# A change to a kernel

A Trainium2 kernel in raw Bass. Each change is traced through the code before it is run; then its result is given, and at the end why.

## The inputs

The reference program's inputs, by name, type and shape:

~~~text
r_dense: float32 [512, 13]
r_indices: int32 [26, 512]
L0_rec_emb_tables: float32 [26, 12500, 128]
L0_rec_bw0: float32 [13, 512]
L0_rec_bb0: float32 [512]
L0_rec_bw1: float32 [512, 256]
L0_rec_bb1: float32 [256]
L0_rec_bw2: float32 [256, 128]
L0_rec_bb2: float32 [128]
L0_rec_tw0: float32 [479, 1024]
L0_rec_tb0: float32 [1024]
L0_rec_tw1: float32 [1024, 1024]
L0_rec_tb1: float32 [1024]
L0_rec_tw2: float32 [1024, 512]
L0_rec_tb2: float32 [512]
L0_rec_tw3: float32 [512, 256]
L0_rec_tb3: float32 [256]
L0_rec_tw4: float32 [256, 1]
L0_rec_tb4: float32 [1]
~~~

## The kernel

This version passes the check below. Lines that stand in the diff are not repeated here, as marked.

~~~python
from contextlib import ExitStack
import concourse.bass as bass
from concourse import mybir
ALU = mybir.AluOpType
ACT = mybir.ActivationFunctionType
F32 = mybir.dt.float32
F32R = mybir.dt.float32r
I32 = mybir.dt.int32
U32 = mybir.dt.uint32
# ... lines 10 to 48 stand in the diff
        def sem(name):
            return ctx.enter_context(nc.semaphore(name))
        place = [(nc.sbuf_base + 31) // 32 * 32]
        def at(name, shape, dt, offset):
            return nc.alloc_sbuf_tensor_at(name, shape, dt, offset=offset)
        def new(name, shape, dt=F32):
            size = 4
            for n in shape[1:]:
                size *= n
            offset = place[0]
            place[0] += (size + 31) // 32 * 32
            return at(name, shape, dt, offset), offset
        def parts(name, shape):
# ... lines 62 to 84 stand in the diff
        w5, _ = new("w5", [P, n4])
        b5, _ = new("b5", [P, 1])
# ... lines 87 to 100 stand in the diff
        idx_i = at("idx_i", [n_tab, B], I32, zs_at)
        idx_n = at("idx_n", [n_tab, B], F32, zs_at + 4 * B)
        idx_f = at("idx_f", [n_tab, B], F32, zs_at + 8 * B)
        early = [w3_at]
        def new_early(name, shape, dt=F32):
            size = 4
            for n in shape[1:]:
                size *= n
            early[0] += (size + 31) // 32 * 32
            return at(name, shape, dt, early[0] - (size + 31) // 32 * 32)
        bot0 = new_early("bot0", [P, U0 // P, B])
        bot1 = new_early("bot1", [P, U1 // P, B])
        bw0s = new_early("bw0s", [n_dense, U0])
        bw1s = new_early("bw1s", [P, U0 // P, U1])
        bw2s = new_early("bw2s", [P, U1 // P, emb])
        den = new_early("den", [P, CHUNKS * n_dense])
        denT = new_early("denT", [n_dense, B])
        brow = new_early("brow", [7, P])
        bcol = new_early("bcol", [P, 7])
        b0 = new_early("b0", [P, n1])
        xh = new_early("x_hi", [P, B], F32R)
        xl = new_early("x_lo", [P, B], F32R)
        assert early[0] <= w3_at + 2 * 4 * K2 * n3
        feat_ps = [ctx.enter_context(nc.psum_tensor(f"feat_ps{i}", [P, BANK], F32)) for i in range(2)]
# ... lines 125 to 130 stand in the diff
        idx_in, den_in, bias_in, bot_w_in = sem("idx_in"), sem("den_in"), sem("bias_in"), sem("bot_w_in")
        prow_in, b0_in, tail_in = sem("prow_in"), sem("b0_in"), sem("tail_in")
        w_in = [sem(f"w_in{i}") for i in range(9)]
# ... lines 134 to 164 stand in the diff
        @block.gpsimd
        def _(pool):
            pool.memset(ident[:, :], 0.0).then_inc(ident_step, 1)
# ... lines 168 to 197 stand in the diff
            sp.dma_start(brow[4:6, :], bb1.rearrange("(m p) -> m p", p=P)).then_inc(bias_in, DMA)
            sp.dma_start(brow[6:7, :], bb2.rearrange("(m p) -> m p", p=P)).then_inc(bias_in, DMA)
            sp.dma_start(bw1s[:, :, :], bw1.rearrange("(k p) n -> p k n", p=P)).then_inc(bot_w_in, DMA)
# ... lines 201 to 207 stand in the diff
            sp.dma_start(w4raw[:, :, :], tw3.rearrange("(k p) n -> p k n", p=P)).then_inc(w_in[W4], DMA)
            sp.dma_start(b1[:, :], tb1.partition_broadcast(P)).then_inc(tail_in, DMA)
            sp.dma_start(b2[:, :], tb2.partition_broadcast(P)).then_inc(tail_in, DMA)
            sp.dma_start(b3[:, :], tb3.partition_broadcast(P)).then_inc(tail_in, DMA)
            sp.dma_start(w5[:, :], tw4.rearrange("n o -> (n o)").partition_broadcast(P)).then_inc(tail_in, DMA)
            sp.dma_start(b5[:, :], tb4.partition_broadcast(P)).then_inc(tail_in, DMA)
            for c in range(CHUNKS):
                sp.wait_ge(sum_read[0], c + 1)
                sp.wait_ge(sum_read[1], c + 1)
                stage = (sums, xpart)[c % 2]
                sp.dma_start(xpart_dram[c * P * n1:(c + 1) * P * n1].rearrange("(p n) -> p n", p=P), stage[:, :]).then_inc(xp_stored[c % 2], DMA)
            w3_rows = tw2.rearrange("(k p) n -> p k n", p=P)
            for i in range(2):
                sp.dma_start(w3raw[:, 4 * i:4 * i + 4, :], w3_rows[:, 4 * i:4 * i + 4, :]).then_inc(w_in[W3A + i], DMA)
            sp.wait_ge(xp_stored[0], DMA * (CHUNKS // 2))
            sp.wait_ge(xp_stored[1], DMA * (CHUNKS // 2))
            sp.dma_start(xpart[:, :], xpart_dram[0:P * n1].rearrange("(p n) -> p n", p=P)).then_inc(xp_loaded, DMA)
            def pairs_through_dram(start, copied, stored):
                flat = gram_dram[bass.ds(start, GRAM)]
                by_row = flat[0:NF * JW * P].rearrange("(i j b) -> i j b", i=NF, j=JW)
                skewed = flat.rearrange("(i j b) -> i j b", i=NF, j=JW + 1)
                sp.wait_ge(gram_even, copied)
                sp.wait_ge(gram_odd, copied)
                sp.dma_start(by_row[:, JA:NF, :], zs[32:32 + NF, 0:NF - JA, :]).then_inc(gram_stored, DMA)
# ... lines 232 to 249 stand in the diff
                gram_at = sp.snap((c + 1) * GRAM)
                sp.wait_ge(sum_read[0], shared)
                sp.wait_ge(sum_read[1], shared)
                sp.dma_start(xpart[:, :], xpart_dram[bass.ds(xpart_at, P * n1)].rearrange("(p n) -> p n", p=P)).then_inc(xp_loaded, DMA)
                pairs_through_dram(gram_at, copied, stored)
            sp.wait_ge(prob_done, 1)
            sp.dma_start(out.rearrange("(p c) o -> p (c o)", c=CHUNKS), prob[:, :]).then_inc(out_done, DMA)
            sp.wait_ge(out_done, DMA)
        @block.scalar
        def _(act):
            def cut(i):
                act.wait_ge(w_in[i], 3 * DMA if i == W1 else DMA)
# ... lines 262 to 331 stand in the diff
        def _(dve):
# ... lines 333 to 372 stand in the diff
                dve.tensor_copy(logit[:, bass.ds(c, 1)], dotc[:, :]).then_inc(logit_done, 1)
            steps = [0]
            def link(ins):
                steps[0] += 1
                ins.then_inc(chain, 1)
                dve.wait_ge(chain, steps[0])
            dve.wait_ge(idx_in, 2 * DMA)
            link(dve.tensor_scalar(idx_n[:, :], idx_i[:, :], 0.0, float(vocab), ALU.is_lt, ALU.mult))
            link(dve.tensor_tensor(idx_f[:, :], idx_n[:, :], idx_i[:, :], ALU.add))
            link(dve.tensor_scalar(idx_n[:, :], idx_f[:, :], 0.0, float(vocab - 1), ALU.max, ALU.min))
            link(dve.tensor_scalar(idx_f[:, :], idx_n[:, :], tbase[:, 0:1], None, ALU.add))
            dve.wait_ge(early_turned, 1)
            dve.tensor_copy(rows[:, :], turn_ps[0][:, 0:CHUNKS * n_tab]).then_inc(turn_lo[0], 1)
# ... lines 386 to 399 stand in the diff
                if c >= 2:
# ... lines 401 to 459 stand in the diff
            def product(dst, left, right, first, last):
                pe.matmul(dst, left[0], right[0], start=first, stop=False)
# ... lines 462 to 554 stand in the diff
            for c in range(CHUNKS):
                t = pe.transpose(turn_ps[0][:, c * n_tab:(c + 1) * n_tab], by_chunk[:, c, :], ident[0:n_tab, 0:n_tab])
            t.then_inc(early_turned, 1)
            pe.wait_ge(den_in, DMA)
            for c in range(CHUNKS):
                t = pe.transpose(turn_ps[1][0:n_dense, c * P:(c + 1) * P], den[:, c * n_dense:(c + 1) * n_dense],
# ... lines 561 to 607 stand in the diff
def kernel(**inputs):
    import numpy as np
    import concourse.bacc as bacc
    from concourse.bass_utils import run_bass_kernel_spmd
    nc = bacc.Bacc("TRN2", target_bir_lowering=False, num_devices=1)
    arrays, args = {}, []
    def give(name, a):
        arrays[name] = a
        args.append(nc.dram_tensor(name, a.shape, mybir.dt.from_np(a.dtype), kind="ExternalInput").ap())
    for name in _INS:
        give(f"in_{name}", np.ascontiguousarray(inputs[name]))
    n_tab, vocab, emb = inputs["L0_rec_emb_tables"].shape
    give("pair_row", np.array(pair_rows(n_tab + 1, emb), np.uint32))
    give("table_base", (np.arange(n_tab, dtype=np.float32) * vocab).reshape(n_tab, 1))
    batch = inputs["r_dense"].shape[0]
    args.append(nc.dram_tensor("out_0", (batch, 1), F32, kind="ExternalOutput").ap())
    dlrm_program(nc, *args)
    r = run_bass_kernel_spmd(nc, [arrays], core_ids=[0])
    return r.results[0]["out_0"]
~~~

## The check

Each version is built for the chip and then run in the instruction-level simulator with its race detector on. The run must end, and the outputs must be finite and agree with the reference within bounds. A version can fail by a data race, a semaphore race, a deadlock, NaN or inf, wrong values, a read of memory that it has not written, or a refusal by the build. The simulator fills memory that was never written with NaN and refuses most reads of bytes that still belong to an earlier tile.

## Change 1, to the kernel above

~~~diff
--- before.py
+++ after.py
@@ -10,39 +10,29 @@
 P = 128
 BANK = 512
 GROUPS = (4, 3, 3, 3) * 2
-SLOTS = 4
 DMA = 16
 def pair_rows(n_feat, first_row):
-    table = [[first_row] * 3 for _ in range(P)]
     def row(i, j):
         a, b = min(i, j % n_feat), max(i, j % n_feat)
         return first_row + a * n_feat - a * (a + 1) // 2 + b - a - 1
-    for q in range(4):
-        for i in range(n_feat):
-            for t in range(3):
-                table[32 * q + i][t] = row(i, i + 1 + 3 * q + t)
-    for t in range(3):
-        for r in range(5):
-            table[n_feat + r][t] = row(5 * t + r, 5 * t + r + 13)
-        for r in range(4):
-            table[32 + n_feat + r][t] = row(15 + 4 * t + r, 15 + 4 * t + r + 13)
-    return table
+    near = [[row(i, i + 1 + 3 * q + t) for t in range(3)] for i in range(n_feat) for q in range(4)]
+    far = [[row(n_feat // 3 * t + r, n_feat // 3 * t + r + 13) for t in range(3)] for r in range(n_feat // 3)]
+    return near + far
 def dlrm_program(nc, dense, indices, tables, bw0, bb0, bw1, bb1, bw2, bb2,
                  tw0, tb0, tw1, tb1, tw2, tb2, tw3, tb3, tw4, tb4, pair_row, table_base, out):
     B, n_dense = dense.shape
     n_tab, vocab, emb = tables.shape
     CHUNKS = B // P
     NF = n_tab + 1
-    FS = NF + 1
     n1, n2, n3, n4 = tw0.shape[1], tw1.shape[1], tw2.shape[1], tw3.shape[1]
     U0, U1 = bw0.shape[1], bw1.shape[1]
     K1, K2, K3 = n1 // P, n2 // P, n3 // P
     NG = len(GROUPS)
     FIRST = [sum(GROUPS[:g]) for g in range(NG)]
-    SLOT0 = [sum(GROUPS[:s]) for s in range(SLOTS)]
     ZS = 16
     ZR = P // ZS
     JA = 14
+    PK = NF * (NF - 1) // 2 // 3
     JW = NF + 13
     assert (emb, NF, n1, n2, n3, n4) == (P, 27, 1024, 1024, 512, 256) and sum(GROUPS) == n_tab
     with ExitStack() as ctx:
@@ -62,23 +52,25 @@
             hi, hi_at = new(name + "_hi", shape, F32R)
             lo, lo_at = new(name + "_lo", shape, F32R)
             return hi, lo, at(name + "_raw", shape, F32, lo_at), hi_at, lo_at
-        w1h, w1l, w1raw, _, _ = parts("w1", [P, 3, n1])
+        w1h, w1l, w1raw, _, _ = parts("w1", [PK, 3, n1])
         w2h, w2l, w2raw, _, _ = parts("w2", [P, K1, n2])
         w3h, w3l, w3raw, w3_at, _ = parts("w3", [P, K2, n3])
         w4h, w4l, w4raw, _, _ = parts("w4", [P, K3, n4])
-        fh, _ = new("feat_hi", [P, P, FS], F32R)
-        fl, _ = new("feat_lo", [P, P, FS], F32R)
-        rh, _ = new("pair_hi", [P, 3, P], F32R)
-        rl, _ = new("pair_lo", [P, 3, P], F32R)
+        feat, _ = new("feat", [P, P, NF])
+        rh, _ = new("pair_hi", [PK, 3, P], F32R)
+        rl, _ = new("pair_lo", [PK, 3, P], F32R)
         rraw = rl[:, :, :].bitcast(F32)
         h1h, h1_at = new("h1_hi", [P, K1, P], F32R)
         h1l, h1l_at = new("h1_lo", [P, K1, P], F32R)
         h2h, _ = new("h2_hi", [P, K2, P], F32R)
         h2l, _ = new("h2_lo", [P, K2, P], F32R)
-        gat, _ = new("gathered", [P, sum(GROUPS[:SLOTS]), emb])
+        h3h, _ = new("h3_hi", [P, K3, P], F32R)
+        h3l, _ = new("h3_lo", [P, K3, P], F32R)
+        gat, _ = new("gathered", [P, n_tab, emb])
         zs, zs_at = new("gram", [P, JA, P])
         xpart, _ = new("xpart", [P, n1])
         sums, _ = new("sums", [P, n1])
+        sums3, _ = new("sums3", [P, n3])
         b1, _ = new("b1", [P, n2])
         b2, _ = new("b2", [P, n3])
         b3, _ = new("b3", [P, n4])
@@ -87,14 +79,12 @@
         xT, _ = new("xT", [P, B])
         ident, _ = new("ident", [P, P])
         rows, _ = new("rows", [P, CHUNKS * n_tab], U32)
-        prow, _ = new("prow", [P, 3], U32)
+        prow, _ = new("prow", [PK, 3], U32)
         tbase, _ = new("tbase", [n_tab, 1])
         dotc, _ = new("dotc", [P, 1])
         logit, _ = new("logit", [P, CHUNKS])
         prob, _ = new("prob", [P, CHUNKS])
         assert place[0] <= nc.sbuf_usable_end, place[0] - nc.sbuf_usable_end
-        h3h = at("h3_hi", [P, K3, P], F32R, h1_at)
-        h3l = at("h3_lo", [P, K3, P], F32R, h1l_at)
         w0h = at("w0_hi", [P, n1], F32R, h1_at)
         w0l = at("w0_lo", [P, n1], F32R, h1l_at)
         w0raw = at("w0_raw", [P, n1], F32, h1l_at)
@@ -125,6 +115,7 @@
         gram_ps = [ctx.enter_context(nc.psum_tensor(f"gram_ps{i}", [P, BANK], F32)) for i in range(2)]
         sum_ps = [ctx.enter_context(nc.psum_tensor(f"sum_ps{i}", [P, BANK], F32)) for i in range(2)]
         turn_ps = [ctx.enter_context(nc.psum_tensor(f"turn_ps{i}", [P, BANK], F32)) for i in range(2)]
+        early_ps = [sum_ps[0], sum_ps[1], gram_ps[0], gram_ps[1]]
         GRAM = NF * (JW + 1) * P
         gram_dram = nc.dram_tensor("gram_dram", (CHUNKS * GRAM,), F32, kind="Internal").ap()
         xpart_dram = nc.dram_tensor("xpart_dram", (CHUNKS * P * n1,), F32, kind="Internal").ap()
@@ -134,31 +125,33 @@
         w_hi, w_lo = sem("w_hi"), sem("w_lo")
         ident_step, ident_ready = sem("ident_step"), sem("ident_ready")
         chain = sem("vector_chain")
-        cleared = sem("cleared")
         early_turned, bcol_ready = sem("early_turned"), sem("bcol_ready")
-        bot_full, bot_read = sem("bot_full"), sem("bot_read")
-        x_hi, x_lo = sem("x_hi_ready"), sem("x_lo_ready")
+        bot_full = sem("bot_full")
+        bot_act, bot_dve = sem("bot_read_scalar"), sem("bot_read_vector")
+        x_hi, x_raw, x_lo = sem("x_hi_ready"), sem("x_ready"), sem("x_lo_ready")
         xp_full = sem("xp_full")
         xp_stored = [sem(f"xp_stored{i}") for i in range(2)]
         xp_loaded = sem("xp_loaded")
-        slot_loaded = [sem(f"slot_loaded{s}") for s in range(SLOTS)]
+        loaded = [sem(f"group_loaded{g}") for g in range(NG)]
         turned = sem("features_turned")
-        feat_hi, feat_lo = sem("feat_hi_ready"), sem("feat_lo_ready")
+        feat_x, feat_even, feat_odd = sem("feat_x"), sem("feat_even"), sem("feat_odd")
         gram_done = sem("gram_done")
         gram_even, gram_odd = sem("gram_even"), sem("gram_odd")
         gram_stored, pair_loaded = sem("gram_stored"), sem("pair_loaded")
         pair_hi, pair_lo = sem("pair_hi_ready"), sem("pair_lo_ready")
         sum_full = [sem(f"sum_full{i}") for i in range(2)]
+        third_full, fourth_full = sem("third_full"), sem("fourth_full")
         sum_read = [sem(f"sum_read{i}") for i in range(2)]
+        third_read, fourth_read = sem("third_read"), sem("fourth_read")
         turn_full = [sem(f"turn_full{i}") for i in range(2)]
         turn_hi = [sem(f"turn_hi{i}") for i in range(2)]
         turn_lo = [sem(f"turn_lo{i}") for i in range(2)]
         dot_done, logit_done, prob_done, out_done = (
             sem("dot_done"), sem("logit_done"), sem("prob_done"), sem("out_done"))
-        W0, W2A, W1, W3A, W4 = 0, 1, 5, 6, 8
+        W0, W1, W2A, W3A, W4 = 0, 1, 2, 6, 8
         piece = [(w0h[:, :], w0l[:, :], w0raw[:, :])]
+        piece += [(w1h[:, :, :], w1l[:, :, :], w1raw[:, :, :])]
         piece += [(w2h[:, 2 * i:2 * i + 2, :], w2l[:, 2 * i:2 * i + 2, :], w2raw[:, 2 * i:2 * i + 2, :]) for i in range(4)]
-        piece += [(w1h[:, :, :], w1l[:, :, :], w1raw[:, :, :])]
         piece += [(w3h[:, 4 * i:4 * i + 4, :], w3l[:, 4 * i:4 * i + 4, :], w3raw[:, 4 * i:4 * i + 4, :]) for i in range(2)]
         piece += [(w4h[:, :, :], w4l[:, :, :], w4raw[:, :, :])]
         block = ctx.enter_context(nc.Block())
@@ -168,30 +161,29 @@
             pool.wait_ge(ident_step, 1)
             pool.affine_select(out=ident[:, :], in_=ident[:, :], compare_op=ALU.not_equal, fill=1.0,
                                base=0, pattern=[[-1, P]], channel_multiplier=1).then_inc(ident_ready, 1)
+            pool.wait_ge(prow_in, DMA)
+            for t in range(3):
+                pool.indirect_dma_start(
+                    out=w1raw[:, t, :], out_offset=None, in_=tw0,
+                    in_offset=bass.IndirectOffsetOnAxis(ap=prow[:, t:t + 1], axis=0),
+                ).then_inc(w_in[W1], DMA)
             pool.wait_ge(turn_lo[0], 1)
             all_rows = tables.rearrange("t v e -> (t v) e")
             for c in range(CHUNKS):
                 for g, size in enumerate(GROUPS):
-                    s, fill = g % SLOTS, NG // SLOTS * c + g // SLOTS
-                    if fill > 0:
-                        pool.wait_ge(turned, NG * c + g - SLOTS + 1)
-                    for k in range(size):
-                        col = c * n_tab + FIRST[g] + k
+                    if c > 0:
+                        pool.wait_ge(turned, NG * (c - 1) + g + 1)
+                    for k in range(FIRST[g], FIRST[g] + size):
+                        col = c * n_tab + k
                         pool.indirect_dma_start(
-                            out=gat[:, SLOT0[s] + k, :], out_offset=None, in_=all_rows,
+                            out=gat[:, k, :], out_offset=None, in_=all_rows,
                             in_offset=bass.IndirectOffsetOnAxis(ap=rows[:, col:col + 1], axis=0),
-                        ).then_inc(slot_loaded[s], DMA)
-                if c == 0:
-                    pool.wait_ge(prow_in, DMA)
-                    for t in range(3):
-                        pool.indirect_dma_start(
-                            out=w1raw[:, t, :], out_offset=None, in_=tw0,
-                            in_offset=bass.IndirectOffsetOnAxis(ap=prow[:, t:t + 1], axis=0),
-                        ).then_inc(w_in[W1], DMA)
+                        ).then_inc(loaded[g], DMA)
         @block.sync
         def _(sp):
             sp.dma_start(idx_i[:, :], indices).then_inc(idx_in, DMA)
             sp.dma_start(tbase[:, :], table_base).then_inc(idx_in, DMA)
+            sp.dma_start(prow[:, :], pair_row).then_inc(prow_in, DMA)
             sp.dma_start(den[:, :], dense.rearrange("(p c) k -> p (c k)", c=CHUNKS)).then_inc(den_in, DMA)
             sp.dma_start(bw0s[:, :], bw0).then_inc(bot_w_in, DMA)
             sp.dma_start(brow[0:4, :], bb0.rearrange("(m p) -> m p", p=P)).then_inc(bias_in, DMA)
@@ -201,7 +193,6 @@
             sp.dma_start(bw2s[:, :, :], bw2.rearrange("(k p) n -> p k n", p=P)).then_inc(bot_w_in, DMA)
             sp.dma_start(w0raw[:, :], tw0[0:P, :]).then_inc(w_in[W0], DMA)
             sp.dma_start(b0[:, :], tb0.partition_broadcast(P)).then_inc(b0_in, DMA)
-            sp.dma_start(prow[:, :], pair_row).then_inc(prow_in, DMA)
             w2_rows = tw1.rearrange("(k p) n -> p k n", p=P)
             for i in range(4):
                 sp.dma_start(w2raw[:, 2 * i:2 * i + 2, :], w2_rows[:, 2 * i:2 * i + 2, :]).then_inc(w_in[W2A + i], DMA)
@@ -232,18 +223,13 @@
                 sp.dma_start(by_row[0:13, 1:JA, :], zs[0:13, 1:JA, :]).then_inc(gram_stored, DMA)
                 sp.dma_start(by_row[14:NF, NF:JW, :], zs[14:NF, 0:13, :]).then_inc(gram_stored, DMA)
                 sp.wait_ge(gram_stored, stored)
-                for q in range(4):
-                    sp.dma_start(rraw[32 * q:32 * q + NF, :, :],
-                                 skewed[:, 1 + 3 * q:4 + 3 * q, :]).then_inc(pair_loaded, DMA)
-                far = skewed[:, 13, :]
-                sp.dma_start(rraw[NF:NF + 5, :, :],
-                             far[0:15, :].rearrange("(t r) b -> r t b", t=3)).then_inc(pair_loaded, DMA)
-                sp.dma_start(rraw[32 + NF:32 + NF + 4, :, :],
-                             far[15:NF, :].rearrange("(t r) b -> r t b", t=3)).then_inc(pair_loaded, DMA)
-            sp.wait_ge(cleared, 3)
+                sp.dma_start(rraw[0:4 * NF, :, :].rearrange("p t b -> p (t b)"),
+                             skewed[:, 1:13, :].rearrange("i (q t) b -> i q (t b)", q=4)).then_inc(pair_loaded, DMA)
+                sp.dma_start(rraw[4 * NF:PK, :, :],
+                             skewed[:, 13, :].rearrange("(t r) b -> r t b", t=3)).then_inc(pair_loaded, DMA)
             pairs_through_dram(0, ZR, 3 * DMA)
             with sp.Fori(0, CHUNKS - 1) as c:
-                shared = sp.snap(3 * c + CHUNKS + 1)
+                shared = sp.snap(2 * c + CHUNKS + 1)
                 copied = sp.snap(ZR * c + 2 * ZR)
                 stored = sp.snap(3 * DMA * c + 6 * DMA)
                 xpart_at = sp.snap((c + 1) * (P * n1))
@@ -262,70 +248,71 @@
                 act.activation(piece[i][0], piece[i][2], ACT.Copy).then_inc(w_hi, 1)
             def bottom_feature(c):
                 act.wait_ge(gram_done, ZR * c)
-                act.activation(fh[:, :, 0], xT[:, bass.ds(c * P, P)], ACT.Copy).then_inc(feat_hi, 1)
+                act.activation(feat[:, :, 0], xT[:, bass.ds(c * P, P)], ACT.Copy).then_inc(feat_x, 1)
             def features(c, g):
                 n = GROUPS[g]
                 act.wait_ge(turned, NG * c + g + 1)
-                act.activation(fh[:, :, 1 + FIRST[g]:1 + FIRST[g] + n],
-                               feat_ps[g % 2][:, 0:n * P].rearrange("p (f b) -> p b f", f=n),
-                               ACT.Copy).then_inc(feat_hi, 1)
+                act.activation(feat[:, :, 1 + FIRST[g]:1 + FIRST[g] + n],
+                               feat_ps[0][:, 0:n * P].rearrange("p (f b) -> p b f", f=n),
+                               ACT.Copy).then_inc(feat_even, 1)
             def gram_out(c):
                 act.wait_ge(gram_stored, 3 * DMA * c)
                 for r in range(0, ZR, 2):
                     act.wait_ge(gram_done, ZR * c + r + 1)
-                    table = gram_ps[0][0:NF, 0:ZS * FS].rearrange("p (s j) -> p j s", s=ZS)
+                    table = gram_ps[0][0:NF, 0:ZS * NF].rearrange("p (s j) -> p j s", s=ZS)
                     act.activation(zs[0:NF, 0:JA, r * ZS:(r + 1) * ZS], table[:, 0:JA, :],
                                    ACT.Copy).then_inc(gram_even, 1)
                     act.activation(zs[32:32 + NF, 0:NF - JA, r * ZS:(r + 1) * ZS], table[:, JA:NF, :],
                                    ACT.Copy).then_inc(gram_even, 1)
             def pairs(c):
-                act.wait_ge(pair_loaded, 6 * DMA * (c + 1))
+                act.wait_ge(pair_loaded, 2 * DMA * (c + 1))
                 act.activation(rh[:, :, :], rraw[:, :, :], ACT.Copy).then_inc(pair_hi, 1)
             def relu_hi(dst, half, count):
                 act.wait_ge(turn_full[half], count)
                 act.activation(dst, turn_ps[half][:, :].rearrange("p (k b) -> p k b", b=P),
                                ACT.Relu).then_inc(turn_hi[half], 1)
+            def bottom_relu(n, dst):
+                act.wait_ge(bot_full, n + 1)
+                act.activation(dst, early_ps[n % 4][:, :], ACT.Relu, bias=bcol[:, n:n + 1]).then_inc(bot_act, 1)
             act.wait_ge(bcol_ready, 1)
-            for n in range(7):
-                act.wait_ge(bot_full, n + 1)
-                dst = bot0[:, n, :] if n < 4 else bot1[:, n - 4, :] if n < 6 else xT[:, :]
-                act.activation(dst, sum_ps[n % 2][:, :], ACT.Relu, bias=bcol[:, n:n + 1]).then_inc(bot_read, 1)
-            act.wait_ge(bot_read, 7)
-            act.activation(xh[:, :], xT[:, :], ACT.Copy).then_inc(x_hi, 1)
+            bottom_relu(0, bot0[:, 0, :])
+            bottom_relu(2, bot0[:, 2, :])
             cut(W0)
-            act.wait_ge(cleared, 3)
-            act.activation(fh[:, :, 0], xT[:, 0:P], ACT.Copy).then_inc(feat_hi, 1)
-            for g in range(NG):
-                features(0, g)
-                if 2 <= g < 6:
-                    cut(W2A + g - 2)
+            cut(W1)
+            bottom_relu(4, bot1[:, 0, :])
+            features(0, 0)
+            cut(W2A)
+            act.wait_ge(bot_full, 7)
+            act.activation(xh[:, :], early_ps[2][:, :], ACT.Relu, bias=bcol[:, 6:7]).then_inc(x_hi, 1)
+            features(0, 2)
+            act.wait_ge(x_raw, 1)
+            act.activation(feat[:, :, 0], xT[:, 0:P], ACT.Copy).then_inc(feat_x, 1)
+            cut(W2A + 1)
+            features(0, 4)
+            cut(W2A + 2)
+            cut(W2A + 3)
+            features(0, 6)
             gram_out(0)
-            for i in (W1, W3A, W3A + 1, W4):
+            for i in (W3A, W3A + 1, W4):
                 cut(i)
             pairs(0)
+            relu_hi(h1h[:, 0:4, :], 0, 1)
+            relu_hi(h1h[:, 4:8, :], 1, 1)
+            def second_out(c):
+                relu_hi(h2h[:, 0:4, :], 0, 2 * c + 2)
+                relu_hi(h2h[:, 4:8, :], 1, 3 * c + 2)
             with act.Fori(0, CHUNKS - 1) as c:
                 bottom_feature(c + 1)
-                features(c + 1, 0)
-                features(c + 1, 1)
-                relu_hi(h1h[:, 0:4, :], 0, 3 * c + 1)
-                features(c + 1, 2)
-                features(c + 1, 3)
-                relu_hi(h1h[:, 4:8, :], 1, 2 * c + 1)
-                features(c + 1, 4)
-                features(c + 1, 5)
-                relu_hi(h2h[:, 0:4, :], 0, 3 * c + 2)
-                features(c + 1, 6)
-                features(c + 1, 7)
-                relu_hi(h2h[:, 4:8, :], 1, 2 * c + 2)
+                for g in range(0, NG, 2):
+                    features(c + 1, g)
                 gram_out(c + 1)
-                relu_hi(h3h[:, :, :], 0, 3 * c + 3)
+                second_out(c)
                 pairs(c + 1)
-            c = CHUNKS - 1
-            relu_hi(h1h[:, 0:4, :], 0, 3 * c + 1)
-            relu_hi(h1h[:, 4:8, :], 1, 2 * c + 1)
-            relu_hi(h2h[:, 0:4, :], 0, 3 * c + 2)
-            relu_hi(h2h[:, 4:8, :], 1, 2 * c + 2)
-            relu_hi(h3h[:, :, :], 0, 3 * c + 3)
+                relu_hi(h3h[:, :, :], 1, 3 * c + 3)
+                relu_hi(h1h[:, 0:4, :], 0, 2 * c + 3)
+                relu_hi(h1h[:, 4:8, :], 1, 3 * c + 4)
+            second_out(CHUNKS - 1)
+            relu_hi(h3h[:, :, :], 1, 3 * CHUNKS)
             act.wait_ge(logit_done, CHUNKS)
             act.activation(prob[:, :], logit[:, :], ACT.Sigmoid, bias=b5[:, 0:1]).then_inc(prob_done, 1)
         @block.vector
@@ -333,40 +320,39 @@
             def cut(i):
                 dve.wait_ge(w_hi, i + 1)
                 dve.tensor_tensor(piece[i][1], piece[i][2], piece[i][0].bitcast(F32), ALU.subtract).then_inc(w_lo, 1)
-            def bottom_feature(c):
-                dve.wait_ge(feat_hi, (NG + 1) * c + 1)
-                dve.tensor_tensor(fl[:, :, 0], xT[:, bass.ds(c * P, P)], fh[:, :, 0].bitcast(F32),
-                                  ALU.subtract).then_inc(feat_lo, 1)
             def features(c, g):
                 n = GROUPS[g]
-                dve.wait_ge(feat_hi, (NG + 1) * c + g + 2)
-                cols = slice(1 + FIRST[g], 1 + FIRST[g] + n)
-                dve.tensor_tensor(fl[:, :, cols], feat_ps[g % 2][:, 0:n * P].rearrange("p (f b) -> p b f", f=n),
-                                  fh[:, :, cols].bitcast(F32), ALU.subtract).then_inc(feat_lo, 1)
+                dve.wait_ge(turned, NG * c + g + 1)
+                dve.tensor_copy(feat[:, :, 1 + FIRST[g]:1 + FIRST[g] + n],
+                                feat_ps[1][:, 0:n * P].rearrange("p (f b) -> p b f", f=n)).then_inc(feat_odd, 1)
             def gram_out(c):
                 dve.wait_ge(gram_stored, 3 * DMA * c)
                 for r in range(1, ZR, 2):
                     dve.wait_ge(gram_done, ZR * c + r + 1)
-                    table = gram_ps[1][0:NF, 0:ZS * FS].rearrange("p (s j) -> p j s", s=ZS)
+                    table = gram_ps[1][0:NF, 0:ZS * NF].rearrange("p (s j) -> p j s", s=ZS)
                     dve.tensor_copy(zs[0:NF, 0:JA, r * ZS:(r + 1) * ZS], table[:, 0:JA, :]).then_inc(gram_odd, 1)
                     dve.tensor_copy(zs[32:32 + NF, 0:NF - JA, r * ZS:(r + 1) * ZS],
                                     table[:, JA:NF, :]).then_inc(gram_odd, 1)
             def pairs(c):
                 dve.wait_ge(pair_hi, c + 1)
                 dve.tensor_tensor(rl[:, :, :], rraw[:, :, :], rh[:, :, :].bitcast(F32), ALU.subtract).then_inc(pair_lo, 1)
-            def add_bias(half, count, width, bias):
+            def add_bias(half, count, bias):
                 dve.wait_ge(sum_full[half], count)
-                dve.tensor_tensor(sums[:, half * BANK:half * BANK + width], sum_ps[half][:, 0:width], bias,
+                dve.tensor_tensor(sums[:, half * BANK:(half + 1) * BANK], sum_ps[half][:, :], bias,
                                   ALU.add).then_inc(sum_read[half], 1)
             def relu_lo(dst, hi, half, count):
                 dve.wait_ge(turn_hi[half], count)
                 dve.scalar_tensor_tensor(out=dst, in0=turn_ps[half][:, :].rearrange("p (k b) -> p k b", b=P),
                                          scalar=0.0, in1=hi.bitcast(F32), op0=ALU.max,
                                          op1=ALU.subtract).then_inc(turn_lo[half], 1)
+            def third_sums(c):
+                dve.wait_ge(third_full, c + 1)
+                dve.tensor_tensor(sums3[:, :], gram_ps[0][:, :], b2[:, :], ALU.add).then_inc(third_read, 1)
             def last_layer(c):
-                add_bias(1, 3 * c + 3, n4, b3[:, :])
-                dve.wait_ge(sum_read[1], CHUNKS + 3 * c + 3)
-                dve.scalar_tensor_tensor(out=sums[:, BANK + n4:BANK + 2 * n4], in0=sums[:, BANK:BANK + n4], scalar=0.0,
+                dve.wait_ge(fourth_full, c + 1)
+                dve.tensor_tensor(sums3[:, 0:n4], gram_ps[1][:, 0:n4], b3[:, :], ALU.add).then_inc(fourth_read, 1)
+                dve.wait_ge(fourth_read, c + 1)
+                dve.scalar_tensor_tensor(out=sums3[:, n4:2 * n4], in0=sums3[:, 0:n4], scalar=0.0,
                                          in1=w5[:, :], op0=ALU.max, op1=ALU.mult,
                                          accum_out=dotc[:, :]).then_inc(dot_done, 1)
                 dve.wait_ge(dot_done, c + 1)
@@ -386,14 +372,22 @@
             dve.wait_ge(early_turned, 2)
             dve.tensor_copy(denT[:, :], turn_ps[1][0:n_dense, :]).then_inc(turn_lo[1], 1)
             dve.wait_ge(early_turned, 3)
-            dve.tensor_copy(bcol[:, :], gram_ps[0][:, 0:7]).then_inc(bcol_ready, 1)
-            dve.memset(fh[:, :, NF].bitcast(F32), 0.0).then_inc(cleared, 1)
-            dve.memset(fl[:, :, NF].bitcast(F32), 0.0).then_inc(cleared, 1)
-            dve.memset(rraw[:, :, :], 0.0).then_inc(cleared, 1)
+            dve.tensor_copy(bcol[:, :], feat_ps[0][:, 0:7]).then_inc(bcol_ready, 1)
+            dve.wait_ge(bcol_ready, 1)
+            def bottom_relu(n, dst):
+                dve.wait_ge(bot_full, n + 1)
+                return dve.tensor_scalar(dst, early_ps[n % 4][:, :], bcol[:, n:n + 1], 0.0, ALU.add, ALU.max)
+            bottom_relu(1, bot0[:, 1, :]).then_inc(bot_dve, 1)
+            bottom_relu(3, bot0[:, 3, :]).then_inc(bot_dve, 1)
+            cut(W0)
+            cut(W1)
+            bottom_relu(5, bot1[:, 1, :]).then_inc(bot_dve, 1)
+            features(0, 1)
+            cut(W2A)
+            bottom_relu(6, xT[:, :]).then_inc(x_raw, 1)
+            dve.wait_ge(x_raw, 1)
             dve.wait_ge(x_hi, 1)
             dve.tensor_tensor(xl[:, :], xT[:, :], xh[:, :].bitcast(F32), ALU.subtract).then_inc(x_lo, 1)
-            cut(W0)
-            bottom_feature(0)
             dve.wait_ge(b0_in, DMA)
             def share(c):
                 stage = (sums, xpart)[c % 2]
@@ -401,59 +395,52 @@
                     dve.wait_ge(xp_stored[c % 2], DMA * (c // 2))
                 for half in range(2):
                     dve.wait_ge(xp_full, 2 * c + half + 1)
-                    dve.tensor_tensor(stage[:, half * BANK:(half + 1) * BANK], sum_ps[half][:, :],
+                    dve.tensor_tensor(stage[:, half * BANK:(half + 1) * BANK], early_ps[(2 * c + half) % 4][:, :],
                                       b0[:, half * BANK:(half + 1) * BANK], ALU.add).then_inc(sum_read[half], 1)
-            features(0, 0)
             share(0)
-            features(0, 1)
+            features(0, 3)
             share(1)
-            features(0, 2)
+            cut(W2A + 1)
+            features(0, 5)
             share(2)
             share(3)
-            for g in range(3, NG):
-                cut(W2A + g - 3) if g < 7 else None
-                features(0, g)
+            cut(W2A + 2)
+            features(0, 7)
             gram_out(0)
-            for i in (W1, W3A, W3A + 1, W4):
+            for i in (W2A + 3, W3A, W3A + 1, W4):
                 cut(i)
             pairs(0)
             dve.wait_ge(tail_in, 5 * DMA)
+            def first_sums(c):
+                dve.wait_ge(xp_loaded, DMA * (c + 1))
+                add_bias(0, 2 * c + 1, xpart[:, 0:BANK])
+            first_sums(0)
+            add_bias(1, 1, xpart[:, BANK:2 * BANK])
+            relu_lo(h1l[:, 0:4, :], h1h[:, 0:4, :], 0, 1)
+            relu_lo(h1l[:, 4:8, :], h1h[:, 4:8, :], 1, 1)
+            def second_out(c):
+                relu_lo(h2l[:, 0:4, :], h2h[:, 0:4, :], 0, 2 * c + 2)
+                add_bias(1, 2 * c + 2, b1[:, BANK:2 * BANK])
+                relu_lo(h2l[:, 4:8, :], h2h[:, 4:8, :], 1, 3 * c + 2)
             with dve.Fori(0, CHUNKS - 1) as c:
-                bottom_feature(c + 1)
-                features(c + 1, 0)
-                features(c + 1, 1)
-                dve.wait_ge(xp_loaded, DMA * (c + 1))
-                add_bias(0, 3 * c + 1, BANK, xpart[:, 0:BANK])
-                relu_lo(h1l[:, 0:4, :], h1h[:, 0:4, :], 0, 3 * c + 1)
-                add_bias(1, 3 * c + 1, BANK, xpart[:, BANK:2 * BANK])
-                features(c + 1, 2)
-                features(c + 1, 3)
-                relu_lo(h1l[:, 4:8, :], h1h[:, 4:8, :], 1, 2 * c + 1)
-                features(c + 1, 4)
-                add_bias(0, 3 * c + 2, BANK, b1[:, 0:BANK])
-                features(c + 1, 5)
-                relu_lo(h2l[:, 0:4, :], h2h[:, 0:4, :], 0, 3 * c + 2)
-                add_bias(1, 3 * c + 2, BANK, b1[:, BANK:2 * BANK])
-                features(c + 1, 6)
-                features(c + 1, 7)
-                relu_lo(h2l[:, 4:8, :], h2h[:, 4:8, :], 1, 2 * c + 2)
+                for g in range(1, NG, 2):
+                    features(c + 1, g)
+                add_bias(0, 2 * c + 2, b1[:, 0:BANK])
                 gram_out(c + 1)
-                add_bias(0, 3 * c + 3, BANK, b2[:, :])
-                relu_lo(h3l[:, :, :], h3h[:, :, :], 0, 3 * c + 3)
+                second_out(c)
                 pairs(c + 1)
+                third_sums(c)
+                first_sums(c + 1)
+                relu_lo(h3l[:, :, :], h3h[:, :, :], 1, 3 * c + 3)
+                add_bias(1, 2 * c + 3, xpart[:, BANK:2 * BANK])
+                relu_lo(h1l[:, 0:4, :], h1h[:, 0:4, :], 0, 2 * c + 3)
                 last_layer(c)
+                relu_lo(h1l[:, 4:8, :], h1h[:, 4:8, :], 1, 3 * c + 4)
             c = CHUNKS - 1
-            dve.wait_ge(xp_loaded, DMA * (c + 1))
-            add_bias(0, 3 * c + 1, BANK, xpart[:, 0:BANK])
-            relu_lo(h1l[:, 0:4, :], h1h[:, 0:4, :], 0, 3 * c + 1)
-            add_bias(1, 3 * c + 1, BANK, xpart[:, BANK:2 * BANK])
-            relu_lo(h1l[:, 4:8, :], h1h[:, 4:8, :], 1, 2 * c + 1)
-            add_bias(0, 3 * c + 2, BANK, b1[:, 0:BANK])
-            relu_lo(h2l[:, 0:4, :], h2h[:, 0:4, :], 0, 3 * c + 2)
-            add_bias(1, 3 * c + 2, BANK, b1[:, BANK:2 * BANK])
-            relu_lo(h2l[:, 4:8, :], h2h[:, 4:8, :], 1, 2 * c + 2)
-            add_bias(0, 3 * c + 3, BANK, b2[:, :])
-            relu_lo(h3l[:, :, :], h3h[:, :, :], 0, 3 * c + 3)
+            add_bias(0, 2 * c + 2, b1[:, 0:BANK])
+            second_out(c)
+            third_sums(c)
+            relu_lo(h3l[:, :, :], h3h[:, :, :], 1, 3 * c + 3)
             last_layer(c)
         @block.tensor
         def _(pe):
@@ -462,93 +449,88 @@
                 pe.matmul(dst, left[0], right[1], start=False, stop=False)
                 return pe.matmul(dst, left[1], right[0], start=False, stop=last)
             def features(c, g):
-                s = g % SLOTS
                 n = GROUPS[g]
-                pe.wait_ge(slot_loaded[s], DMA * n * (NG // SLOTS * c + g // SLOTS + 1))
-                if not (isinstance(c, int) and c == 0 and g < 2):
-                    pe.wait_ge(feat_lo, (NG + 1) * c + g)
+                pe.wait_ge(loaded[g], DMA * n * (c + 1))
+                if g % 2 == 0:
+                    pe.wait_ge(feat_even, NG // 2 * c + g // 2)
+                else:
+                    pe.wait_ge(feat_odd, NG // 2 * c + g // 2)
                 for k in range(n):
-                    t = pe.transpose(feat_ps[g % 2][:, k * P:(k + 1) * P], gat[:, SLOT0[s] + k, :], ident[:, :])
+                    t = pe.transpose(feat_ps[g % 2][:, k * P:(k + 1) * P], gat[:, FIRST[g] + k, :], ident[:, :])
                 t.then_inc(turned, 1)
             def gram(c):
-                pe.wait_ge(feat_lo, (NG + 1) * (c + 1))
+                pe.wait_ge(feat_x, c + 1)
+                pe.wait_ge(feat_even, NG // 2 * (c + 1))
+                pe.wait_ge(feat_odd, NG // 2 * (c + 1))
                 for r in range(ZR):
                     if r % 2 == 0:
                         pe.wait_ge(gram_even, 2 * (ZR // 2 * c + r // 2))
                     else:
                         pe.wait_ge(gram_odd, 2 * (ZR // 2 * c + r // 2))
                     for s in range(ZS):
-                        b = r * ZS + s
-                        m = product(gram_ps[r % 2][0:NF, s * FS:(s + 1) * FS], (fh[:, b, 0:NF], fl[:, b, 0:NF]),
-                                    (fh[:, b, :], fl[:, b, :]), True, True)
+                        sample = feat[:, r * ZS + s, :]
+                        m = pe.matmul(gram_ps[r % 2][0:NF, s * NF:(s + 1) * NF], sample, sample, start=True, stop=True)
                     m.then_inc(gram_done, 1)
-            def first_layer(half, tiles):
-                cols = slice(half * BANK, (half + 1) * BANK)
-                for t in tiles:
-                    m = product(sum_ps[half][:, :], (rh[:, t, :], rl[:, t, :]), (w1h[:, t, cols], w1l[:, t, cols]),
-                                t == 0, t == 2)
-                if t == 2:
+            def layer(dst, h, w, cols, tiles, count):
+                for k in tiles:
+                    m = product(dst, (h[0][:, k, :], h[1][:, k, :]), (w[0][:, k, cols], w[1][:, k, cols]),
+                                k == 0, k == count - 1)
+                return m
+            halves = [slice(0, BANK), slice(BANK, 2 * BANK)]
+            def first_layer(half):
+                layer(sum_ps[half][:, :], (rh, rl), (w1h, w1l), halves[half], range(3), 3).then_inc(sum_full[half], 1)
+            def second_layer(half, tiles):
+                m = layer(sum_ps[half][:, :], (h1h, h1l), (w2h, w2l), halves[half], tiles, K1)
+                if K1 - 1 in tiles:
                     m.then_inc(sum_full[half], 1)
-            def second_layer(half, tiles):
-                cols = slice(half * BANK, (half + 1) * BANK)
-                for k in tiles:
-                    m = product(sum_ps[half][:, :], (h1h[:, k, :], h1l[:, k, :]), (w2h[:, k, cols], w2l[:, k, cols]),
-                                k == 0, k == K1 - 1)
-                if k == K1 - 1:
-                    m.then_inc(sum_full[half], 1)
-            def turn(half, summed, copied):
-                pe.wait_ge(sum_read[half], CHUNKS + summed)
-                pe.wait_ge(turn_lo[half], 1 + copied)
+            def turn(half, src, uses):
+                pe.wait_ge(turn_lo[half], 1 + uses)
                 for k in range(4):
-                    at_ = half * BANK + k * P
-                    t = pe.transpose(turn_ps[half][:, k * P:(k + 1) * P], sums[:, at_:at_ + P], ident[:, :])
+                    t = pe.transpose(turn_ps[half][:, k * P:(k + 1) * P], src[:, k * P:(k + 1) * P], ident[:, :])
                 t.then_inc(turn_full[half], 1)
-            def mlp_front(c, nxt):
+            def first_and_last(c, before):
+                pe.wait_ge(pair_lo, c + 1)
+                first_layer(0)
+                if before is not None:
+                    pe.wait_ge(third_read, before + 1)
+                    turn(1, sums3[:, :], 3 * before + 2)
+                first_layer(1)
+                pe.wait_ge(sum_read[0], CHUNKS + 2 * c + 1)
+                turn(0, sums[:, 0:BANK], 2 * c)
+                if before is not None:
+                    fourth_layer(before)
+                pe.wait_ge(sum_read[1], CHUNKS + 2 * c + 1)
+                turn(1, sums[:, BANK:2 * BANK], 3 * c)
+            def fourth_layer(c):
+                pe.wait_ge(turn_lo[1], 1 + 3 * c + 3)
+                layer(gram_ps[1][:, 0:n4], (h3h, h3l), (w4h, w4l), slice(0, n4), range(K3), K3).then_inc(fourth_full, 1)
+            def second_and_third(c, nxt):
+                pe.wait_ge(turn_lo[0], 1 + 2 * c + 1)
+                second_layer(0, range(4))
                 if nxt is not None:
-                    features(nxt, 0)
-                    features(nxt, 1)
-                pe.wait_ge(pair_lo, c + 1)
-                pe.wait_ge(sum_read[0], CHUNKS + 3 * c)
-                first_layer(0, range(3))
-                pe.wait_ge(sum_read[1], CHUNKS + 3 * c)
-                first_layer(1, range(2))
-                turn(0, 3 * c + 1, 3 * c)
-                first_layer(1, range(2, 3))
-                if nxt is not None:
-                    features(nxt, 2)
-                    features(nxt, 3)
-                pe.wait_ge(turn_lo[0], 3 * c + 2)
-                second_layer(0, range(4))
-                turn(1, 3 * c + 1, 2 * c)
-                second_layer(1, range(4))
-                if nxt is not None:
-                    features(nxt, 4)
-                pe.wait_ge(turn_lo[1], 2 * c + 2)
+                    for g in range(NG):
+                        features(nxt, g)
+                pe.wait_ge(turn_lo[1], 1 + 3 * c + 1)
                 second_layer(0, range(4, 8))
                 if nxt is not None:
-                    features(nxt, 5)
-                second_layer(1, range(4, 6))
-                turn(0, 3 * c + 2, 3 * c + 1)
-                second_layer(1, range(6, 8))
-                if nxt is not None:
-                    features(nxt, 6)
-                    features(nxt, 7)
-                turn(1, 3 * c + 2, 2 * c + 1)
-            def mlp_back(c):
-                pe.wait_ge(turn_lo[0], 3 * c + 3)
-                for k in range(K2):
-                    if k == 4:
-                        pe.wait_ge(turn_lo[1], 2 * c + 3)
-                    m = product(sum_ps[0][:, :], (h2h[:, k, :], h2l[:, k, :]), (w3h[:, k, :], w3l[:, k, :]),
-                                k == 0, k == K2 - 1)
-                m.then_inc(sum_full[0], 1)
-                turn(0, 3 * c + 3, 3 * c + 2)
-                pe.wait_ge(turn_lo[0], 3 * c + 4)
-                pe.wait_ge(sum_read[1], CHUNKS + 3 * c + 2)
-                for k in range(K3):
-                    m = product(sum_ps[1][:, 0:n4], (h3h[:, k, :], h3l[:, k, :]), (w4h[:, k, :], w4l[:, k, :]),
-                                k == 0, k == K3 - 1)
-                m.then_inc(sum_full[1], 1)
+                    gram(nxt)
+                    pe.wait_ge(sum_read[0], CHUNKS + 2 * c + 2)
+                    turn(0, sums[:, 0:BANK], 2 * c + 1)
+                    second_layer(1, range(8))
+                else:
+                    second_layer(1, range(4))
+                    pe.wait_ge(sum_read[0], CHUNKS + 2 * c + 2)
+                    turn(0, sums[:, 0:BANK], 2 * c + 1)
+                    second_layer(1, range(4, 8))
+                pe.wait_ge(gram_even, ZR * (c + 1 if nxt is None else c + 2))
+                pe.wait_ge(turn_lo[0], 1 + 2 * c + 2)
+                third = (gram_ps[0][:, :], (h2h, h2l), (w3h, w3l), slice(0, n3))
+                layer(*third, range(1), K2)
+                pe.wait_ge(sum_read[1], CHUNKS + 2 * c + 2)
+                turn(1, sums[:, BANK:2 * BANK], 3 * c + 1)
+                layer(*third, range(1, 4), K2)
+                pe.wait_ge(turn_lo[1], 1 + 3 * c + 2)
+                layer(*third, range(4, 8), K2).then_inc(third_full, 1)
             pe.wait_ge(ident_ready, 1)
             pe.wait_ge(chain, 4)
             by_chunk = idx_f[:, :].rearrange("f (p c) -> f c p", c=CHUNKS)
@@ -561,47 +543,53 @@
                                  ident[:, :])
             t.then_inc(early_turned, 1)
             pe.wait_ge(bias_in, 3 * DMA)
-            pe.transpose(gram_ps[0][:, 0:7], brow[:, :], ident[0:7, 0:7]).then_inc(early_turned, 1)
+            pe.transpose(feat_ps[0][:, 0:7], brow[:, :], ident[0:7, 0:7]).then_inc(early_turned, 1)
             pe.wait_ge(turn_lo[1], 1)
             pe.wait_ge(bot_w_in, 3 * DMA)
-            for n in range(7):
-                if n >= 2:
-                    pe.wait_ge(bot_read, n - 1)
-                if n < 4:
-                    m = pe.matmul(sum_ps[n % 2][:, :], bw0s[:, n * P:(n + 1) * P], denT[:, :], start=True, stop=True)
-                elif n < 6:
-                    pe.wait_ge(bot_read, 4)
-                    for k in range(4):
-                        m = pe.matmul(sum_ps[n % 2][:, :], bw1s[:, k, (n - 4) * P:(n - 3) * P], bot0[:, k, :],
-                                      start=k == 0, stop=k == 3)
-                else:
-                    pe.wait_ge(bot_read, 6)
-                    for k in range(2):
-                        m = pe.matmul(sum_ps[n % 2][:, :], bw2s[:, k, :], bot1[:, k, :], start=k == 0, stop=k == 1)
+            for n in range(4):
+                pe.matmul(early_ps[n][:, :], bw0s[:, n * P:(n + 1) * P], denT[:, :], start=True,
+                          stop=True).then_inc(bot_full, 1)
+            pe.wait_ge(bot_act, 2)
+            pe.wait_ge(bot_dve, 2)
+            for n in range(2):
+                for k in range(4):
+                    m = pe.matmul(early_ps[n][:, :], bw1s[:, k, n * P:(n + 1) * P], bot0[:, k, :],
+                                  start=k == 0, stop=k == 3)
                 m.then_inc(bot_full, 1)
-            features(0, 0)
-            pe.wait_ge(bot_read, 7)
+                if n == 0:
+                    pe.wait_ge(bcol_ready, 1)
+                    features(0, 0)
+            features(0, 1)
+            pe.wait_ge(bot_act, 3)
+            pe.wait_ge(bot_dve, 3)
+            for k in range(2):
+                m = pe.matmul(early_ps[2][:, :], bw2s[:, k, :], bot1[:, k, :], start=k == 0, stop=k == 1)
+            m.then_inc(bot_full, 1)
+            features(0, 2)
+            pe.wait_ge(w_lo, W0 + 1)
             pe.wait_ge(x_lo, 1)
-            pe.wait_ge(w_lo, W0 + 1)
             for c in range(CHUNKS):
                 for half in range(2):
-                    if c >= 1:
-                        pe.wait_ge(sum_read[half], c)
-                    cols = slice(half * BANK, (half + 1) * BANK)
-                    product(sum_ps[half][:, :], (xh[:, c * P:(c + 1) * P], xl[:, c * P:(c + 1) * P]),
-                            (w0h[:, cols], w0l[:, cols]), True, True).then_inc(xp_full, 1)
-                if c < 2:
-                    features(0, c + 1)
-            for g in range(3, NG):
-                features(0, g)
+                    if c >= 2:
+                        pe.wait_ge(sum_read[half], c - 1)
+                    product(early_ps[(2 * c + half) % 4][:, :], (xh[:, c * P:(c + 1) * P], xl[:, c * P:(c + 1) * P]),
+                            (w0h[:, halves[half]], w0l[:, halves[half]]), True, True).then_inc(xp_full, 1)
+                if c < 3:
+                    features(0, 3 + c)
+            features(0, 6)
+            features(0, 7)
+            for half in range(2):
+                pe.wait_ge(sum_read[half], CHUNKS)
             gram(0)
             pe.wait_ge(w_lo, W4 + 1)
+            first_and_last(0, None)
             with pe.Fori(0, CHUNKS - 1) as c:
-                mlp_front(c, c + 1)
-                gram(c + 1)
-                mlp_back(c)
-            mlp_front(CHUNKS - 1, None)
-            mlp_back(CHUNKS - 1)
+                second_and_third(c, c + 1)
+                first_and_last(c + 1, c)
+            second_and_third(CHUNKS - 1, None)
+            pe.wait_ge(third_read, CHUNKS)
+            turn(1, sums3[:, :], 3 * CHUNKS - 1)
+            fourth_layer(CHUNKS - 1)
 _INS = ["r_dense", "r_indices"] + ["L0_rec_" + n for n in (
     "emb_tables", "bw0", "bb0", "bw1", "bb1", "bw2", "bb2", "tw0", "tb0", "tw1", "tb1", "tw2", "tb2",
     "tw3", "tb3", "tw4", "tb4")]
~~~

### Trace

1. Hunks in order.
   - Constants: SLOTS, FS and 27→28 padding go; `pair_rows` becomes 108 near + 9 far rows; PK = 351/3 = 117.
   - Allocation: w1, rh, rl, prow shrink to 117 partitions; fh/fl become one F32 `feat` [P,P,27]; gat holds 26 rows; h3 and `sums3` get their own space.
   - PSUM: `early_ps` names sum_ps and gram_ps together.
   - Semaphores: `cleared`, `feat_hi/lo`, `bot_read`, `slot_loaded` go; `loaded[g]`, `feat_x/even/odd`, `bot_act/dve`, `x_raw`, `third_*`, `fourth_*` arrive; W1 becomes piece 1.
   - pool: W1 gathers first, table gathers per group. sp: two pair DMAs, `shared` at 2c+CHUNKS+1.
   - act, dve, pe: even groups on act, odd on dve; the bottom layers are split; third layer in gram_ps[0], fourth in gram_ps[1]; loops rotated.

2. Space. `early_ps` is read whole into 512-wide tiles, so B = 512, CHUNKS = 4. Bytes per partition: w1 24576, w2 65536, w3 32768, w4 8192, feat 13824, rh+rl 3072, h1 8192, h2 8192, h3 4096, gat 13312, zs 7168, xpart+sums 8192, sums3 2048, b1+b2+b3 7168, w5 1024, b5 32, xT 2048, ident 512, rows 416, five small tiles 160. The sum is 210528. The version before gives 210528−13824−13312−2048−4096+28672+6656 = 212576, and it fits under the same assert. The new one is 2048 smaller.

3. Pair table against pair data. Near row p = 4i+q, column t names pair (i, i+1+3q+t). The data is `skewed[:, 1:13, :]` as `i (q t) b -> i q (t b)`, so p = 4i+q holds j = 1+3q+t. skewed[i,j] is flat row 41i+j = by_row[i, i+j]; at most 26+13 = 39 < 40. Far: t*9+r on both sides. All 117 partitions are written, 108+9, so the removed memset of rraw leaves no NaN.
   The first pair DMA has destination [108,384] and source [27,4,384]. Is that legal? Counts are equal, 41472 each, and the last runs match at 384. The Trainium skill's DMA page picks the engine count from each side's own slowest dim (27 and 108 give 9) and reports transfers whose sides are split differently. The destination steps partitions in dim 0 only. Whether the builder demands equal shapes is not printed; this remains a small doubt.

4. Cut order. act: W0, W1, W2A, +1, +2, +3, W3A, W3A+1, W4, so w_hi = i+1 each time. dve has the same order. pe waits w_lo 1 and 9. W1 gathers wait prow_in, three increments, `3 * DMA`. Matches.

5. Gathers. Pool for c=1, g=0 waits turned ≥ 1, after the pe transposes of group 0, chunk 0. pe waits `loaded[g]` at 16·n·(c+1); the next fill is issued only after that one was consumed, so no partial counts mix.

6. Bottom start. Matmuls 0..3 fill the four early banks (bot_full 1–4). act reads 0 and 2, dve 1 and 3. pe waits bot_act 2, bot_dve 2, then n=0 into bank 0 (bot_full 5), features(0,0) after `bcol_ready` (feat_ps[0] held the bias transpose), n=1 (6), features(0,1). act's relu 4 waits 5, dve's relu 5 waits 6; bot_act 3 and bot_dve 3 release matmul 6 into early_ps[2]. No loop of waits: act's W0 and W1 cuts need only DMAs.

7. early_ps[2] is then read by act, `act.activation(xh[:, :], early_ps[2][:, :]...)`, and by dve, `bottom_relu(6, xT[:, :])`. Does anything order the two? Each waits bot_full ≥ 7; dve waits x_hi only afterwards. No direct order exists. Both are reads, so no bytes conflict, but the PSUM page of the Trainium skill says act and dve reads of one bank at once collide. As to overlap: dve's `cut(W2A)` waits w_hi 3, which act raises when its own cut ends, immediately before xh. dve then has 2048 fp32 elements per partition to subtract, while act has 512. If bot_full 7 is already up, act's read ends first. If matmul 6 is late, both start together. This is an unordered read pair, possible as a conflict but not certain to be seen.

8. Shared layer. pe c=0 uses banks 0,1 (readers closed by bot_act/bot_dve 3); c=1 uses 2,3 (closed by x_lo, since dve follows x_hi and its own reads); c=2 waits sum_read 1; c=3 waits 2. features(0,5) needs feat_odd 2, that is dve features(0,3), which comes after share(0); pe has issued both already. features(0,7) needs feat_odd 3, from dve features(0,5), before share(2). No deadlock. gram(0) follows sum_read 4 on both halves.

9. Gram. 16·27 = 432 columns fit a bank; every matmul is start and stop, so bit clearing costs nothing. Padding column 27 is no longer read. feat overwrite for chunk c+1: act waits gram_done 8(c+1), and dve has waited the same value in its r=7 gram_out. act and dve write disjoint columns.

10. MLP counts. turn_ps[0] has two uses per chunk, turn_ps[1] three. First trip c=0: turn_lo[0] 2, then turn_lo[1] 2, sum_read[0] 6, gram_even 16, turn_lo[0] 3, turn_lo[1] 3, third_full 1; then third_read 1, turn 3, turn_lo[1] 4, fourth_full 1. act's counts 2c+2, 3c+2, 3c+3, 2c+3, 3c+4 give 2, 2, 3, 3, 4: equal. Middle c=1: 4, 5, 6, 5, 7. Tail c=3: 8, 11, 12; the last turn waits 1+11 = 12, and dve's h2 relu supplies the twelfth.

11. gram_ps reuse. Third layer waits gram_even 8(c+2), so act is done. Fourth waits turn_lo[1] 3c+4, raised after dve's gram_out. The next gram writes gram_ps[1] only after turn_lo[1] 3c+2, and dve raises that after `last_layer(c-1)`. gram_ps[0] is closed by third_read. Interrupted accumulations (second and third layer) see only writes to other banks.

12. rraw reload for c+1 waits sum_read 2c+5 on both halves, which follows the first-layer matmuls reading rl and the reads of xpart. sums3: third_sums(c) follows the third turn of c−1 through turn_hi and relu_lo. w3 loads into the early region follow sum_read 4, after xh, xl and b0 are finished.

13. Weighing: counts, banks and data close. The riskiest new access is the double read of early_ps[2]. For bytes, read against read closes it, and the w_hi stagger makes overlap unlikely; a detector counting unordered bank reads would report B. The unequal-shape DMA is second. A pass is forecast, with B the main alternative.

Verdict before the run: it passes the check (chance of passing: 64 in 100).

### Result

The version failed with a data race.

~~~text
PsumBankConflict: PSUM bank conflict (core 0): Activation READ(gram_ps0) and the earlier DVE READ(gram_ps0) both use PSUM bank 2, partitions 0-31, and nothing orders them: the earlier instruction is DVE instruction #15 and engine Activation is only synchronized with DVE instructions through #12.
Prior Instruction I-746 : DVE TensorScalarPtr wait:S[bot_full]>=7 out=[dt.float32@xT_80_set:[[512, 128], [1, 512]]] in=[dt.float32@gram_ps0_set:[[512, 128], [1, 512]], dt.float32@bcol_102_set+6:[[7, 128], [1, 1]], 0] op0=AluOpType.add reverse0=False op1=AluOpType.max reverse1=False apply_transpose=False is_tensor_scalar_addr=False is_scalar_tensor_tensor=False is_tensor_tensor_scan=False negate_second_output=False  update:S[x_ready]++1
Current Instruction I-585 : ACT Activation wait:S[bot_full]>=7 out=[dt.float32r@x_hi_104_set:[[512, 128], [1, 512]]] in=[dt.float32@gram_ps0_set:[[512, 128], [1, 512]], dt.float32@bcol_102_set+6:[[7, 128], [1, 1]], 1, 0] func=ActivationFunctionType.Relu  update:S[x_hi_ready]++1
~~~

## Trying a fix

Step 7 found this fault. `early_ps[2]` is gram_ps0, bank 2; the dve read is I-746, the act read I-585, both behind `bot_full` 7. A repair must order them: act can wait on `x_raw`, which I-746 raises, while dve waits on `x_hi` only afterwards.

~~~diff
--- before.py
+++ after.py
@@ -284,4 +284,5 @@
             cut(W2A)
             act.wait_ge(bot_full, 7)
+            act.wait_ge(x_raw, 1)
             act.activation(xh[:, :], early_ps[2][:, :], ACT.Relu, bias=bcol[:, 6:7]).then_inc(x_hi, 1)
             features(0, 2)
~~~

The act read now starts only after I-746 has completed. No cycle arises: before I-746, dve needs only `w_hi` 3, `turned` 2 and `bot_full` 7, none of which depends on the act read. No count changes, and the later `x_raw` wait merely becomes redundant. The other early banks have one reader per fill. The remaining risk is a later fault in the rotated loops, which the first message would have hidden. Chance of passing: 82 in 100.

The patched version passed the check.

The run confirms that act's wait on `x_raw` orders the two reads, and that no later fault fails the check; the patched version was not run on a chip. It cures the fault. The forecast's "only" is loose: dve earlier also waits `idx_in`, `early_turned`, `bcol_ready` and others, none needing act's read. Making `xh` from `xT` behind that wait would also remove the second read of the bank (not run).

## Why change 1 failed

The deciding rule is in the message and on the PSUM page of the Trainium skill: accesses of two engines to one bank and quadrant must be ordered, reads against reads included. In the first kernel act alone read the bottom layers' results from PSUM, and made `xh` from `xT` in SBUF after `act.wait_ge(bot_read, 7)`.

On a chip (not run), overlapping reads would raise `PSUM_COLLISION` and mostly return wrong data; without overlap in time there is no harm.

The trace in hindsight. Step 7 found the pair and the missing order, then discounted it: "possible as a conflict but not certain to be seen". Step 13 went further: "For bytes, read against read closes it". It let expected timing and the absence of a write outweigh the finding, although it named a detector that counts unordered bank reads. The result shows that the check counts a PSUM bank conflict that nothing orders as a data race, and step 7 itself cited the page on act and dve reads colliding.

The relative lengths of the two engines' cuts give no order. An order missing from the semaphores is missing on every schedule, so the data race was the finding to forecast.

Step 3's doubt about the pair DMA with unequal shapes did not materialise: the patched version keeps that DMA and passes. The byte total in step 2 and the counts in step 10 recount correctly.

To carry over. When a change gives one PSUM bank and quadrant a second reader on another engine, require a semaphore that orders the two accesses even if both only read; a shared producer wait or expected timing does not order them.
